# A change to a kernel

A Trainium2 kernel in raw Bass. Each change is traced through the code before it is run; then its result is given, and at the end why.

## The inputs

From the reference program:

~~~python
kernel_name = 'mk_hybrid_d1_jaxref_r8_65fd55'
~~~

The reference program's inputs, by name, type and shape:

~~~text
L0_attn_a_x: float32 [4, 1024, 128]
L0_attn_a_conv_w: float32 [128, 1, 4]
L0_attn_a_conv_b: float32 [128]
L0_attn_a_qk_w: float32 [256, 128]
L0_attn_a_v_w: float32 [256, 128]
L0_attn_a_g_w: float32 [256, 128]
L0_attn_a_g_b: float32 [256]
L0_attn_a_o_w: float32 [128, 256]
L0_attn_a_ln_g: float32 [128]
L0_attn_a_ln_b: float32 [128]
L0_attn_a_freqs: float32 [16, 16]
L0_attn_a_gamma: float32 [16, 1, 1]
L0_attn_b_Wq: float32 [128, 128]
L0_attn_b_Wk: float32 [128, 128]
L0_attn_b_Wv: float32 [128, 128]
L0_attn_b_Wo: float32 [128, 128]
L0_ffn_wqkv: float32 [2, 128, 1536]
L0_ffn_q_scale: float32 [2, 64]
L0_ffn_k_scale: float32 [2, 64]
L0_ffn_wo: float32 [2, 512, 128]
L0_ffn_ln_g: float32 [2, 128]
L0_ffn_ln_b: float32 [2, 128]
L0_ffn_w1: float32 [2, 128, 682]
L0_ffn_b1: float32 [2, 682]
L0_ffn_w2: float32 [2, 341, 128]
L0_ffn_b2: float32 [2, 128]
~~~

## The kernel

This version passes the check below. Parts that the changes do not touch are left out, as marked.

~~~python
import math
from contextlib import ExitStack
import concourse.bass as bass
from concourse import mybir
P = 128
NB, T = 4, 1024
NT = T // P
PAD = 4
EPS = 1e-5
F32 = mybir.dt.float32
BF16 = mybir.dt.bfloat16
ALU = mybir.AluOpType
ACT = mybir.ActivationFunctionType
AX_X = mybir.AxisListType.X
DEPTH = 2
NH, DH = 8, 64
INNER = NH * DH
NPAIR = NH // 2
WIN = 64
# ... lines 20 to 23 left out
QUAD = 4
NQ = NH // QUAD
NSTEP = NB * NQ
LAG = 3
PR = 4
CT = 2
TABLES = 1 + 10 * CT + 2
BH, BD = 16, 8
BG = 4
# ... lines 33 to 38 stand in the diff
    def at(self, g, k):
        return g * self.per + (self.credit + k)
def allocators(nc, ctx, prefix):
    def sb(name, shape, dt=F32):
        return ctx.enter_context(nc.sbuf_tensor(prefix + name, shape, dt))
    def ps(name, shape, dt=F32):
        return ctx.enter_context(nc.psum_tensor(prefix + name, shape, dt))
    def sem(name):
        return nc.alloc_semaphore(prefix + name)
    return sb, ps, sem
class Norm:
    def __init__(self, sem, keep, chunks, banks, dst, rs, sq):
        self.keep, self.chunks, self.banks = keep, chunks, banks
        self.dst, self.rs, self.sq = dst, rs, sq
# ... lines 53 to 75 left out
    def scalar(self, act):
        for c in range(self.chunks + 1):
            if c < self.chunks:
# ... lines 79 to 81 left out
                act.activation(self.sq[:, c % 2, :], self.dst(c), ACT.Square).then_inc(self.s_squared, 1)
            if c >= 1:
                v = c - 1
                act.wait_ge(self.s_var, v + 1)
                act.activation(self.rs(v), self.banks[2 + v % 2][:, :], ACT.Ln,
                               bias=self.keep["eps"][:, :]).then_inc(self.s_ln, 1)
        for c in range(self.chunks):
            act.wait_ge(self.s_ln, self.chunks)
            act.activation(self.rs(c), self.rs(c), ACT.Exp, scale=-0.5).then_inc(self.s_rstd, 1)
# ... lines 91 to 98 left out
def half_columns(buffer, pad=0):
    return lambda c: buffer[:, c // 2, pad + c % 2 * 512:pad + (c % 2 + 1) * 512]
def ffn_stage(nc, d, keep, stage):
    X, ident = keep["X"], keep["ident"]
    with nc.cleanup_on_exit(), ExitStack() as ctx:
        sb, ps, sem = allocators(nc, ctx, f"ffn{stage}_")
# ... lines 105 to 107 left out
        Wo = sb("Wo", [P, NPAIR, P])
# ... lines 109 to 112 left out
        QS = sb("QS", [P, 2, DH])
        rope = sb("rope", [P, 2, NT, 2, DH])
# ... lines 115 to 117 left out
        SQ = sb("SQ", [P, 2, NH, DH])
# ... lines 119 to 122 left out
        T1 = sb("T1", [P, 2, 2, NH, DH])
# ... lines 124 to 129 left out
        NM = sb("NM", [P, PR, QUAD])
        DEN = sb("DEN", [P, PR, QUAD])
        RDEN = sb("RDEN", [P, PR, QUAD])
        PB = sb("PB", [P, PR, QUAD, P])
        PT = sb("PT", [P, 2, QUAD, P])
# ... lines 135 to 142 left out
        norm = Norm(sem, keep, NB * T // 512, [proj_ps[0], proj_ps[1], score_ps[0], score_ps[1]],
                    dst=half_columns(Y[:, 0], PAD), rs=half_columns(U, PAD),
                    sq=T1[:, 0, :, :, :].rearrange("p c h k -> p c (h k)"))
        s_const, s_attn_w, s_mlp_w, s_zero, s_pads, s_scaled, s_added = (
            sem(n) for n in ("const", "attn_w", "mlp_w", "zero", "pads", "scaled", "added"))
        s_half = sem("half")
        count = lambda name, per, credit=0: Count(sem(name), per, credit)
# ... lines 150 to 158 left out
        scores, negmax, probs = count("scores", NSTEP, NSTEP), count("negmax", NSTEP), count("probs", NSTEP, 2)
        rden, normed = count("rden", NSTEP), count("normed", NSTEP)
# ... lines 161 to 169 left out
        PROJ_USE = [("q", 2), ("k", 2), ("v", 2), ("qt", 1), ("kt", 1)]
# ... lines 171 to 175 left out
        def wait_proj_bank(pe, kind, b, g):
            step, place = divmod(proj_use(kind, b) - 2, len(PROJ_USE))
            was, ahead = PROJ_USE[place]
# ... lines 179 to 190 left out
        def groups(eng, enter, attention, quad, mlp, mlp_at=MLP_AT):
# ... lines 192 to 236 left out
        def cols(t, late=0):
# ... lines 238 to 240 left out
        def _(sp):
# ... lines 242 to 257 left out
        def _(pe):
# ... lines 259 to 268 left out
            def attention(name, n, g, t, l):
                if name in ("proj_qk", "proj_v"):
# ... lines 271 to 274 left out
                    for c, kind in ((0, "q"), (1, "k")) if name == "proj_qk" else ((2, "v"),):
                        wait_proj_bank(pe, kind, b, g)
                        done = v_proj if kind == "v" else qk_proj
# ... lines 278 to 616 left out
def attn_a_stage(nc, d, keep):
    X, ident = keep["X"], keep["ident"]
    with nc.cleanup_on_exit(), ExitStack() as ctx:
        sb, ps, sem = allocators(nc, ctx, "attn_a_")
        XIN = sb("XIN", [P, NB * NT, P])
        XN = sb("XN", [P, NB, PAD + T])
        Wq, Wv, Wg = sb("Wq", [P, CT, P]), sb("Wv", [P, CT, P]), sb("Wg", [P, CT, P])
        Wo = sb("Wo", [P, CT, P])
# ... lines 625 to 635 left out
        ones = sb("ones", [P, T])
        shift = sb("shift", [P, 1])
        XC = sb("XC", [P, T])
        SQ = sb("SQ", [P, T])
# ... lines 640 to 646 left out
        RS = sb("RS", [P, NB, T])
        bank = [ps(f"bank{i}", [P, 512]) for i in range(8)]
# ... lines 649 to 655 left out
        s_x, s_w, s_xt, s_xe, s_zero, s_tab, s_gp, s_trig, s_sin, s_gamma, s_angle = (
            sem(n) for n in ("x", "w", "xt", "xe", "zero", "tab", "gp", "trig", "sin", "gamma", "angle"))
        count = lambda name, per, credit=0: Count(sem(name), per, credit)
# ... lines 659 to 661 left out
        q_ready, kcos, decayed, av, avg, summed, scaled, out_ready = (
            count(n, 1, 1) for n in ("q_ready", "kcos", "decayed", "av", "avg", "summed", "scaled", "out_ready"))
        conv = count("conv", 4)
        o_mm, o_read = count("o_mm", 1, 1), count("o_read", 1, 1)
        s_gained, s_added = sem("gained"), sem("added")
# ... lines 667 to 669 left out
        def _(sp):
# ... lines 671 to 676 left out
        def _(pool):
# ... lines 678 to 697 left out
        def _(pe):
# ... lines 699 to 740 left out
        def _(act):
# ... lines 742 to 751 left out
            def halves(dst, banks, func, **more):
# ... lines 753 to 772 left out
        def _(dve):
# ... lines 774 to 803 left out
            for c in range(CT):
                ang_c = cos[:, c, :]
                def done(ins):
                    nonlocal k
                    k += 1
                    ins.then_inc(s_trig, 1)
                    dve.wait_ge(s_trig, k)
# ... lines 811 to 828 left out
            with dve.Fori(0, NB) as b:
# ... lines 830 to 843 left out
                for c in range(CT):
# ... lines 845 to 848 left out
                    dve.tensor_tensor(Q[:, PAD:PAD + T], RAW[:, :], RN[:, :], ALU.mult).then_inc(q_ready.sem, 1)
# ... lines 850 to 863 left out
                    dve.tensor_tensor(A[:, :], A[:, :], G[:, :], ALU.mult).then_inc(avg.sem, 1)
# ... lines 865 to 868 left out
                    dve.tensor_tensor(M[:, :], M[:, :], rdecay[:, c, :], ALU.mult).then_inc(scaled.sem, 1)
                    dve.wait_ge(scaled.sem, scaled.at(n, 1))
# ... lines 871 to 873 left out
                    dve.tensor_tensor(OUT[:, c, :], M[:, :], Q[:, PAD:PAD + T], ALU.mult).then_inc(out_ready.sem, 1)
# ... lines 875 to 878 left out
                last.then_inc(o_read.sem, 1)
            end.vector(dve)
            for c in range(end.chunks):
                dve.wait_ge(end.s_out, c + 1)
                x = X[:, c * 512:(c + 1) * 512]
                dve.scalar_tensor_tensor(out=x, in0=end.dst(c), scalar=lg[:, 0:1], in1=x,
                                         op0=ALU.mult, op1=ALU.add).then_inc(s_gained, 1)
                dve.wait_ge(s_gained, c + 1)
                dve.tensor_scalar(x, x, lb[:, :], None, ALU.add).then_inc(s_added, 1)
            dve.wait_ge(s_added, end.chunks)
def wait(eng, sem, value):
    if not isinstance(value, int) or value > 0:
        eng.wait_ge(sem, value)
def attn_b_stage(nc, d, keep):
    X = keep["X"]
    with nc.cleanup_on_exit(), ExitStack() as ctx:
        sb, ps, sem = allocators(nc, ctx, "attn_b_")
        XN = sb("XN", [P, NB, T])
        XB = sb("XB", [P, T])
        W = sb("W", [P, 4, P])
        Wv, Wo = sb("Wv", [P, P]), sb("Wo", [P, P])
        rope = sb("rope", [P, 4, T])
        causal = sb("causal", [P, 2, P], BF16)
# ... lines 902 to 960 stand in the diff
                work(b)
        def chunk_keys(i, c):
            return c * 512, min((c + 1) * 512, (i + 1) * P)
        block = ctx.enter_context(nc.Block())
        @block.sync
        def _(sp):
            for i, n in enumerate(("WqT", "WqpT", "WkT", "WkpT")):
                sp.dma_start(W[:, i, :], d[n]).then_inc(s_w, 16)
            sp.dma_start(Wv[:, :], d["WvT"]).then_inc(s_w, 16)
# ... lines 970 to 977 stand in the diff
                    sp.dma_start(qk_dram[w][:, bass.ds(b * P, P), :].rearrange("a c t -> c a t"), RP[:, w, :, :])\
                      .then_inc(s_parts_out[w], 16)
# ... lines 980 to 1032 stand in the diff
                for w in range(4):
                    wait(pe, turned.sem, turned.at(b, w - 1))
                    for h in range(2):
                        last = pe.matmul(s2_ps[w % 2][:, h * 512:(h + 1) * 512], W[:, w, :],
                                         XB[:, h * 512:(h + 1) * 512], start=True, stop=True)
                    last.then_inc(ab_mm.sem, 1)
                wait(pe, v_copied.sem, v_copied.at(b, 0))
                for t in range(NT):
                    last = pe.matmul(s1_ps[t // 4][:, t % 4 * P:(t % 4 + 1) * P], XB[:, t * P:(t + 1) * P], Wv[:, :],
                                     start=True, stop=True)
                last.then_inc(v_mm.sem, 1)
# ... lines 1044 to 1125 stand in the diff
            def split(b):
                for w in range(2):
                    act.wait_ge(rsum.sem, rsum.at(b, w + 1))
                    wait(act, s_parts_out[w], 16 * b)
                    act.activation(RP[:, w, 0, :], R[:, :], ACT.Copy).then_inc(p1.sem, 1)
# ... lines 1131 to 1164 stand in the diff
                        wait(dve, p3.sem, p3.at(b, 0))
                    for i, dst in enumerate((T1, T2)):
                        dve.wait_ge(ab_mm.sem, ab_mm.at(b, 2 * w + i + 1))
                        wait(dve, rsum.sem, rsum.at(b, w))
                        for h in range(2):
                            half = slice(h * 512, (h + 1) * 512)
                            last = dve.tensor_tensor(dst[:, half], s2_ps[i][:, half], rope[:, 2 * w + i, half], ALU.mult)
                        last.then_inc(turned.sem, 1)
                    dve.wait_ge(turned.sem, turned.at(b, 2 * w + 2))
                    wait(dve, p3.sem, p3.at(b, w))
                    dve.tensor_tensor(R[:, :], T1[:, :], T2[:, :], ALU.add).then_inc(rsum.sem, 1)
                    dve.wait_ge(p1.sem, p1.at(b, w + 1))
                    dve.wait_ge(rsum.sem, rsum.at(b, w + 1))
                    dve.tensor_tensor(R[:, :], R[:, :], RP[:, w, 0, :], ALU.subtract).then_inc(r1.sem, 1)
                    dve.wait_ge(p2.sem, p2.at(b, w + 1))
                    dve.wait_ge(r1.sem, r1.at(b, w + 1))
                    dve.tensor_tensor(RP[:, w, 2, :], R[:, :], RP[:, w, 1, :], ALU.subtract).then_inc(p3.sem, 1)
                dve.wait_ge(v_mm.sem, v_mm.at(b, 1))
                for g in range(BH // BG):
# ... lines 1184 to 1264 stand in the diff
        sb, ps, sem = allocators(nc, ctx, "out_")
        O = sb("O", [P, NB * NT, P])
        bank = [ps(f"bank{i}", [P, 512]) for i in range(4)]
        s_turned, s_copied, s_stored = sem("turned"), sem("copied"), sem("stored")
# ... lines 1269 to 1271 left out
        def _(pe):
            for n in range(N):
                if n >= 4:
                    pe.wait_ge(s_copied, n - 3)
                for i in range(4):
                    at = (4 * n + i) * P
                    last = pe.transpose(bank[n % 4][:, i * P:(i + 1) * P], X[:, at:at + P], ident[:, :])
                last.then_inc(s_turned, 1)
        @block.vector
        def _(dve):
            for n in range(N):
                dve.wait_ge(s_turned, n + 1)
                dve.tensor_copy(O[:, 4 * n:4 * n + 4, :].rearrange("p t c -> p (t c)"), bank[n % 4][:, :])\
                   .then_inc(s_copied, 1)
        @block.sync
        def _(sp):
            for n in range(N):
                sp.wait_ge(s_copied, n + 1)
                b, t = n // 2, n % 2 * 4
                sp.dma_start(out[b, t * P:(t + 4) * P, :].rearrange("(t p) c -> p t c", p=P),
                             O[:, 4 * n:4 * n + 4, :]).then_inc(s_stored, 16)
            sp.wait_ge(s_stored, 16 * N)
def network(nc, d, out):
    part = lambda name: {k[len(name) + 1:]: v for k, v in d.items() if k.startswith(name + "_")}
    shared = part("shared")
    with ExitStack() as ctx:
        sb = lambda name, shape, dt=F32: ctx.enter_context(nc.sbuf_tensor(name, shape, dt))
        keep = {"X": sb("X", [P, NB * T]), "ident": sb("ident", [P, P]), "identb": sb("identb", [P, P], BF16),
# ... lines 1300 to 1314 left out
def xpos_tables(np):
    half = np.arange(0, DH, 2, dtype=np.float32)
# ... lines 1317 to 1320 left out
    scale = base[None, :] ** ((t - T // 2) / (WIN // 2)).astype(np.float64)[:, None]
# ... lines 1322 to 1335 left out
def kernel(**inputs):
# ... lines 1337 to 1345 left out
    arrays = {
        "shared_ident": np.eye(P, dtype=np.float32),
        "shared_identb": np.eye(P, dtype=np.float32).astype(bf16),
        "shared_mean": np.full((P, P), 1.0 / P, np.float32),
        "shared_centre": (np.eye(P) - 1.0 / P).astype(np.float32),
        "shared_eps": np.full((P, 1), EPS, np.float32),
        "attn_a_x": a["attn_a_x"],
        "attn_a_pos": np.arange(T, dtype=np.float32).reshape(1, T),
        "attn_a_shift": np.full((P, 1), 10 * math.log(2), np.float32),
        "attn_a_heads16": np.kron(np.eye(P // 16), np.ones((16, 16))).astype(np.float32),
# ... lines 1356 to 1363 left out
        "attn_a_g_b": tiles(a["attn_a_g_b"]),
        "attn_a_ln_g": column(a["attn_a_ln_g"]),
        "attn_a_ln_b": column(a["attn_a_ln_b"]),
        "ffn_band": band_masks(np).astype(bf16),
# ... lines 1368 to 1373 stand in the diff
        "attn_b_WkpT": a["attn_b_Wk"][pairs].T,
        "attn_b_WvT": a["attn_b_Wv"].T,
        "attn_b_WoT": a["attn_b_Wo"].T,
    }
    chunked = lambda v: np.concatenate([v, np.zeros(v.shape[:-1] + (NHC * HC - HID_DIM,), v.dtype)], -1)\
# ... lines 1379 to 1390 left out
    for name, value in arrays.items():
        feeds[f"in_{name}_dram"] = np.ascontiguousarray(value)
        d[name] = nc.dram_tensor(f"in_{name}_dram", value.shape, mybir.dt.from_np(value.dtype),
                                 kind="ExternalInput").ap()
# ... lines 1395 to 1397 left out
~~~

## The check

Each version is built for the chip and then run in the instruction-level simulator with its race detector on. The run must end, and the outputs must be finite and agree with the reference within bounds. A version can fail by a data race, a semaphore race, a deadlock, NaN or inf, wrong values, a read of memory that it has not written, or a refusal by the build. The simulator fills memory that was never written with NaN and refuses most reads of bytes that still belong to an earlier tile.

## Change 1, to the kernel above

~~~diff
--- before.py
+++ after.py
@@ -33,6 +33,9 @@
 NG = NB * BH // BG
 PARTS = 3
 KS9 = PARTS * PARTS * BD
+VCOLS = 32
+RING = 3
+TURN_SLOT = 5
 class Count:
     def __init__(self, sem, per, credit=0):
         self.sem, self.per, self.credit = sem, per, credit
@@ -902,59 +905,77 @@
         T1, T2 = sb("T1", [P, T]), sb("T2", [P, T])
         R = sb("R", [P, T])
         RP = sb("RP", [P, 2, PARTS, T], BF16)
-        VB = sb("VB", [P, NG, NT, BG, BD + 1])
-        VQ = sb("VQ", [P, BG, NT, BD + 1])
-        QS = sb("QS", [KS9 + PARTS, BG, T], BF16)
-        KS = sb("KS", [KS9 + PARTS, BG, T], BF16)
-        ones = sb("ones", [PARTS, BG, T], BF16)
-        NX = sb("NX", [P, 2, 2, NT])
-        NM = sb("NM", [P, 2, NT])
-        NP = sb("NP", [P, 2, PARTS, NT], BF16)
-        NR = sb("NR", [P, 2, NT])
-        zeros = sb("zeros", [P, NT])
-        MT = sb("MT", [PARTS * NT, 2, P], BF16)
-        PT = sb("PT", [P, 4, T])
-        OS = sb("OS", [BD + 1, 2, T])
-        OA = sb("OA", [P, 2, T])
-        DA = sb("DA", [P, 2, T])
-        DEN = sb("DEN", [P, NB * BH * T // P])
+        VB = sb("VB", [P, NG, NT, BG, BD])
+        VQ = sb("VQ", [P, 2, BG, NT, VCOLS])
+        QS = sb("QS", [KS9 + PARTS, RING, BG, T], BF16)
+        KS = sb("KS", [KS9 + PARTS, RING, BG, T], BF16)
+        NX = sb("NX", [P, 2, 2, BG, NT])
+        NM = sb("NM", [P, 2, BG * NT])
+        NP = sb("NP", [P, 2, PARTS, BG * NT], BF16)
+        NR = sb("NR", [P, 2, BG * NT])
+        zeros = sb("zeros", [P, BG * NT])
+        MT = sb("MT", [PARTS * BG * NT, 2, P], BF16)
+        PT = sb("PT", [P, 2, BG, T])
+        OS = sb("OS", [P, 2, T])
+        OA, DA = rope[:, 0:2, :], rope[:, 2:4, :]
         s1_ps = [ps(f"s1_{i}", [P, 512]) for i in range(2)]
         o_ps = [ps(f"o_{i}", [P, 512]) for i in range(2)]
         s2_ps = [ps(f"s2_{i}", [P, 1024]) for i in range(2)]
         qk_dram = nc.dram_tensor("attn_b_qk_parts", (2, PARTS, NB * P, T), BF16, kind="Internal").ap()
-        o_dram = nc.dram_tensor("attn_b_o", (NB * BH, BD + 1, T), F32, kind="Internal").ap()
-        rden_dram = nc.dram_tensor("attn_b_rden", (P, NB * BH * T // P), F32, kind="Internal").ap()
         norm = Norm(sem, keep, NB * T // 512, [o_ps[0], o_ps[1], s1_ps[0], s1_ps[1]], dst=half_columns(XN),
-                    rs=half_columns(PT), sq=T1[:, :].rearrange("p (a t) -> p a t", a=2))
-        s_w, s_set, s_zeros = sem("w"), sem("set"), sem("zeros")
+                    rs=half_columns(PT[:, 0]), sq=T1[:, :].rearrange("p (a t) -> p a t", a=2))
+        s_w, s_set, vq_set = sem("w"), sem("set"), sem("vq_set")
         count = lambda name, per: Count(sem(name), per)
         xb, ab_mm, v_mm = count("xb", 1), count("ab_mm", 4), count("v_mm", 1)
         turned, rsum, p1, r1, p2, p3 = (count("rotated", 4), count("rsum", 2), count("p1", 2), count("r1", 2),
                                         count("p2", 2), count("p3", 2))
         s_parts_out = [sem("q_out"), sem("k_out")]
         v_copied = count("v_copied", 1)
-        UNITS = 13
-        TURN = 3
-        s_load = [sem(f"load{h}") for h in range(BG)]
-        s_rows = [sem(f"rows{h}") for h in range(BG)]
-        s_stored = [sem(f"stored{i}") for i in range(2)]
-        s1_mm, s1_read = count("s1_mm", UNITS * BG), count("s1_read", UNITS * BG)
-        parts = count("parts", 4 * BG)
-        maxima = count("maxima", BG)
-        s2_mm, probs, pv = count("s2_mm", NT * BG), count("probs", NT * BG), count("pv", NT * BG)
-        vq, o_read = count("vq", BG), count("o_read", 2 * BG)
-        s_back = [sem("back0"), sem("back1")]
-        s_den = sem("den")
-        s_rden, s_scaled, s_out_mm, s_added = sem("rden"), sem("scaled"), sem("out_mm"), sem("added")
-        CHUNKS = [(i, c) for i in reversed(range(NT)) for c in range(i // 4 + 1)]
-        SLOTS = [1, 1, 1, 1, 1, 1, 2, 2, 2, 1]
-        assert len(CHUNKS) == UNITS - 1 and sum(SLOTS) == UNITS
-        def over_groups(eng, step, last=NG):
-            for h in range(BG):
-                step(0, h, True, h >= 1, h >= 2)
-            with eng.Fori(1, last) as n:
-                for h in range(BG):
-                    step(n, h, True, True, True)
+        s_load = [sem(f"load{i}") for i in range(RING)]
+        s_rows = [sem(f"rows{i}") for i in range(2)]
+        s_back = [[sem(f"back{half}_{i}") for i in range(2)] for half in range(2)]
+        s1_mm, s1_read, maxima, parts = sem("s1_mm"), sem("s1_read"), sem("maxima"), sem("parts")
+        s2_mm, probs, pv, vq = sem("s2_mm"), sem("probs"), sem("pv"), sem("vq")
+        o_read = [sem("o_read0"), sem("o_read1")]
+        s_rden, s_scaled, s_added = sem("rden"), sem("scaled"), sem("added")
+        SETS, LOADS, WLOADS = 3, 6 * BG, 8 + RING
+        def max_heads(i, c):
+            pack = BG if (i, c) in ((0, 0), (4, 1)) else 2 if (i, c) in ((1, 0), (5, 1)) else 1
+            return [(g, pack) for g in range(0, BG, pack)]
+        def max_group(n, slot):
+            m = n + 1 if slot <= TURN_SLOT - 1 else n + 2
+            return m if 0 <= m < NG else None
+        def max_units(slot):
+            i = NT - 1 - slot
+            return [(i, c, g, pack) for c in range(i // 4 + 1) for g, pack in max_heads(i, c)]
+        def exp_heads(j):
+            pack = 1 if j < 4 else 2 if j < 6 else BG
+            return [(g, pack) for g in range(0, BG, pack)]
+        def final_step(b):
+            return min(4 * b + 5, NG)
+        s1_at, s2_at, pv_at = {}, {}, {}
+        for n in range(-2, NG + 1):
+            for slot in range(NT):
+                m = max_group(n, slot)
+                if m is not None:
+                    for i, c, g, pack in max_units(slot):
+                        s1_at[m, i, c, g] = len(s1_at)
+                if slot == TURN_SLOT and 0 <= n + 1 < NG:
+                    s1_at["turn", n + 1] = len(s1_at)
+                if 0 <= n < NG:
+                    for g, pack in exp_heads(slot):
+                        s2_at[n, slot, g] = len(s2_at)
+                    for half in range(slot // 4, 2):
+                        pv_at[n, slot, half] = len(pv_at)
+            for b in range(NB):
+                if n == final_step(b):
+                    for half in range(2):
+                        s1_at["out", b, half] = len(s1_at)
+        def last_max(m):
+            i, c, g, pack = max_units(TURN_SLOT - 1)[-1]
+            return s1_at[m, i, c, g]
+        def last_exp(n, j):
+            return s2_at[n, j, exp_heads(j)[-1][0]]
         def over_sequences(eng, work):
             work(0)
             with eng.Fori(1, NB) as b:
@@ -970,8 +991,9 @@
             sp.dma_start(rope[:, :, :], d["rope"]).then_inc(s_w, 16)
             sp.dma_start(causal[:, :, :], d["causal"]).then_inc(s_w, 16)
             sp.dma_start(Wo[:, :], d["WoT"]).then_inc(s_w, 16)
-            sp.wait_ge(s_set, 1)
-            sp.dma_start(KS[KS9:KS9 + PARTS, :, :], ones[:, :, :]).then_inc(s_w, 16)
+            for k in range(RING):
+                sp.dma_start(KS[KS9:KS9 + PARTS, k, :, :], d["ones"].unsqueeze(1).broadcast_to([PARTS, BG, T]))\
+                  .then_inc(s_w, 16)
             def store_parts(b):
                 for w in range(2):
                     sp.wait_ge(p3.sem, p3.at(b, w + 1))
@@ -980,53 +1002,50 @@
             over_sequences(sp, store_parts)
             for w in range(2):
                 sp.wait_ge(s_parts_out[w], 16 * NB)
-            def load(n, h):
-                rows = bass.ds(n * (BG * BD) + h * BD, BD)
-                for a in range(PARTS):
-                    at = slice(a * PARTS * BD, (a + 1) * PARTS * BD)
-                    q = qk_dram[0][a, rows, :].unsqueeze(0).broadcast_to([PARTS, BD, T])
-                    k = qk_dram[1][:, rows, :]
-                    sp.dma_start(QS[at, h, :], q).then_inc(s_load[h], 16)
-                    sp.dma_start(KS[at, h, :], k).then_inc(s_load[h], 16)
-            for h in range(BG):
-                load(0, h)
-            def step(n, h, s1, turn, s2, ahead=True):
-                k = (h - 1) % BG
-                if turn:
-                    sp.wait_ge(s1_read.sem, s1_read.at(n, UNITS * h + TURN + 1))
-                    sp.dma_start(QS[KS9:KS9 + PARTS, k, :], MT[:, k % 2, :]).then_inc(s_rows[k], 16)
-                if s2:
-                    k = (h - 2) % BG
-                    if ahead:
-                        sp.wait_ge(s2_mm.sem, s2_mm.at(n, NT * (h - 1)))
-                        load(n + (h - 2 - k) // BG + 1, k)
-                    sp.wait_ge(o_read.sem, o_read.at(n, 2 * (h - 1)))
-                    sp.dma_start(o_dram[bass.ds(n * BG + h - 2, 1), :, :].rearrange("a e t -> (a e) t"),
-                                 OS[:, h % 2, :]).then_inc(s_stored[h % 2], 16)
-            over_groups(sp, step, NG - 1)
-            for h in range(BG):
-                step(NG - 1, h, True, True, True, ahead=h < 2)
-            step(NG, 0, False, True, True, ahead=False)
-            step(NG, 1, False, False, True, ahead=False)
-            for i in range(2):
-                sp.wait_ge(s_stored[i], 16 * NG * BG // 2)
-            spread = lambda a: a.rearrange("a e (k t) -> a (e k) t", k=2)
-            sp.dma_start(DEN[:, :], spread(o_dram[:, BD:BD + 1, :])).then_inc(s_den, 16)
-            for b in range(2):
-                sp.dma_start(OA[:, b, :], o_dram[b * BH:(b + 1) * BH, 0:BD, :]).then_inc(s_back[b], 16)
-            sp.wait_ge(s_rden, 1)
-            sp.dma_start(rden_dram, DEN[:, :]).then_inc(s_den, 16)
-            sp.wait_ge(s_den, 32)
-            for b in range(NB):
+            def load(m):
+                for g in range(BG):
+                    rows = slice((m * BG + g) * BD, (m * BG + g + 1) * BD)
+                    for a in range(PARTS):
+                        at = slice(a * PARTS * BD, (a + 1) * PARTS * BD)
+                        q = qk_dram[0][a, rows, :].unsqueeze(0).broadcast_to([PARTS, BD, T])
+                        k = qk_dram[1][:, rows, :]
+                        sp.dma_start(QS[at, m % RING, g, :], q).then_inc(s_load[m % RING], 16)
+                        sp.dma_start(KS[at, m % RING, g, :], k).then_inc(s_load[m % RING], 16)
+            def store_out(n, half):
+                b = n // 4
+                sp.wait_ge(o_read[half], n + 1)
                 if b >= 2:
-                    sp.wait_ge(s_out_mm, b - 1)
-                    sp.dma_start(OA[:, b % 2, :], o_dram[b * BH:(b + 1) * BH, 0:BD, :]).then_inc(s_back[b % 2], 16)
-                rows = rden_dram[2 * b * BH:2 * (b + 1) * BH, :].rearrange("(a k) t -> a (k t)", k=2)
-                sp.dma_start(DA[:, b % 2, :], rows.unsqueeze(1).broadcast_to([BH, BD, T])).then_inc(s_back[b % 2], 16)
+                    sp.wait_ge(s1_mm, s1_at["out", b - 2, half] + 1)
+                else:
+                    sp.wait_ge(turned.sem, 4 * NB)
+                cols = slice(half * 512, (half + 1) * 512)
+                for g in range(BG):
+                    to = slice(n % 4 * 32 + g * BD, n % 4 * 32 + (g + 1) * BD)
+                    sp.dma_start(OA[to, b % 2, cols], OS[32 * g:32 * g + BD, n % 2, cols])\
+                      .then_inc(s_back[half][b % 2], 16)
+                    sp.dma_start(DA[to, b % 2, cols], OS[32 * g + BD:32 * g + 2 * BD, n % 2, cols])\
+                      .then_inc(s_back[half][b % 2], 16)
+            def rows(m):
+                sp.wait_ge(s1_read, s1_at["turn", m] + 1)
+                sp.dma_start(QS[KS9:KS9 + PARTS, m % RING, :, :].rearrange("a g t -> a (g t)"), MT[:, m % 2, :])\
+                  .then_inc(s_rows[m % 2], 16)
+            for m in range(RING):
+                load(m)
+            rows(0)
+            for n in range(NG):
+                if n >= 1:
+                    store_out(n - 1, 1)
+                store_out(n, 0)
+                if n + 1 < NG:
+                    rows(n + 1)
+                if n + RING < NG:
+                    sp.wait_ge(s2_mm, last_exp(n, NT - 1) + 1)
+                    load(n + RING)
+            store_out(NG - 1, 1)
         @block.tensor
         def _(pe):
             norm.tensor(pe, lambda c: X[:, c * 512:(c + 1) * 512])
-            pe.wait_ge(s_w, 16 * 9)
+            pe.wait_ge(s_w, 16 * WLOADS)
             pe.wait_ge(norm.s_out, norm.chunks)
             def project(b):
                 pe.wait_ge(xb.sem, xb.at(b, 1))
@@ -1044,82 +1063,97 @@
             over_sequences(pe, project)
             pe.wait_ge(v_copied.sem, NB)
             pe.wait_ge(turned.sem, 4 * NB)
-            def max_unit(n, h, u):
-                i, c = CHUNKS[u if u < TURN else u - 1]
+            def max_unit(m, i, c, g, pack):
+                k = s1_at[m, i, c, g]
                 lo, hi = chunk_keys(i, c)
-                bank = s1_ps[(UNITS * h + u) % 2]
-                wait(pe, s1_read.sem, s1_read.at(n, UNITS * h + u - 1))
+                width = hi - lo
+                bank = s1_ps[k % 2]
+                wait(pe, s1_read, k - 1)
                 diagonal = hi == (i + 1) * P
                 if diagonal:
-                    pe.matmul(bank[:, hi - lo - P:hi - lo], keep["identb"][:, :], causal[:, 0, :], start=True,
+                    at = bank[:, 0:pack * width].rearrange("p (q w) -> p q w", q=pack)[:, :, width - P:width]
+                    pe.matmul(at, keep["identb"][:, :], causal[:, 0:1, :].broadcast_to([P, pack, P]), start=True,
                               stop=True)
-                pe.matmul(bank[:, 0:hi - lo], QS[0:KS9, h, i * P:(i + 1) * P], KS[0:KS9, h, lo:hi],
-                          start=not diagonal, stop=True, skip_group_check=True).then_inc(s1_mm.sem, 1)
-            def turn_unit(n, h):
-                bank = s1_ps[(UNITS * h + TURN) % 2]
-                k = (h - 1) % BG
-                wait(pe, s1_read.sem, s1_read.at(n, UNITS * h + TURN - 1))
-                pe.wait_ge(parts.sem, parts.at(n, 4 * h))
-                pe.matmul(bank[0:PARTS * NT, 0:P], NP[:, k % 2, :, :].rearrange("p a i -> p (a i)"),
-                          keep["identb"][:, :], start=True, stop=True).then_inc(s1_mm.sem, 1)
-            def exp_unit(n, h, j):
-                k = (h - 2) % BG
+                for q in range(pack):
+                    last = pe.matmul(bank[:, q * width:(q + 1) * width], QS[0:KS9, m % RING, g + q, i * P:(i + 1) * P],
+                                     KS[0:KS9, m % RING, g + q, lo:hi], start=not diagonal, stop=True,
+                                     skip_group_check=True)
+                last.then_inc(s1_mm, 1)
+            def turn_unit(m):
+                k = s1_at["turn", m]
+                pe.wait_ge(s1_read, k - 1)
+                pe.wait_ge(parts, 4 * (m + 1))
+                pe.matmul(s1_ps[k % 2][0:PARTS * BG * NT, 0:P], NP[:, m % 2, :, :].rearrange("p a i -> p (a i)"),
+                          keep["identb"][:, :], start=True, stop=True).then_inc(s1_mm, 1)
+            def exp_unit(n, j, g, pack):
+                k = s2_at[n, j, g]
                 width = T - j * P
-                bank = s2_ps[j % 2]
-                wait(pe, probs.sem, probs.at(n, NT * (h - 2) + j - 1))
+                pitch = T // pack if j < 7 else P
+                bank = s2_ps[k % 2]
+                wait(pe, probs, k - 1)
+                if (j, g) == (0, 0):
+                    pe.wait_ge(s_rows[n % 2], 16 * (n // 2 + 1))
+                each = max(1, 512 // pitch)
+                for q in range(0, pack, each):
+                    at = bank[:, q * pitch:q * pitch + each * min(pitch, 512)]\
+                        .rearrange("p (q w) -> p q w", q=each)[:, :, 0:P]
+                    pe.matmul(at, keep["identb"][:, :], causal[:, 1:2, :].broadcast_to([P, each, P]), start=True,
+                              stop=True)
+                for q in range(pack):
+                    for lo in range(0, width, 512):
+                        hi = min(width, lo + 512)
+                        last = pe.matmul(bank[:, q * pitch + lo:q * pitch + hi],
+                                         KS[:, n % RING, g + q, j * P:(j + 1) * P],
+                                         QS[:, n % RING, g + q, j * P + lo:j * P + hi], start=lo > 0, stop=True,
+                                         skip_group_check=True)
+                last.then_inc(s2_mm, 1)
+            def value_block(n, j, half):
                 if j == 0:
-                    pe.wait_ge(s_rows[k], 16 * (n + 1 + (h - 2 - k) // BG))
-                pe.matmul(bank[:, 0:P], keep["identb"][:, :], causal[:, 1, :], start=True, stop=True)
-                for lo in range(0, width, 512):
-                    hi = min(width, lo + 512)
-                    last = pe.matmul(bank[:, lo:hi], KS[:, k, j * P:(j + 1) * P], QS[:, k, j * P + lo:j * P + hi],
-                                     start=lo > 0, stop=True, skip_group_check=True)
-                last.then_inc(s2_mm.sem, 1)
-            def value_unit(n, h, j):
-                k = (h - 2) % BG
-                if j == 0:
-                    wait(pe, o_read.sem, o_read.at(n, 2 * (h - 2)))
-                    pe.wait_ge(vq.sem, vq.at(n, h - 1))
-                pe.wait_ge(probs.sem, probs.at(n, NT * (h - 2) + j + 1))
-                for half in range(j // 4, 2):
-                    lo, hi = max(j * P, half * 512), (half + 1) * 512
-                    last = pe.matmul(o_ps[half][0:BD + 1, lo - half * 512:512], VQ[:, k, j, :],
-                                     PT[:, j % 4, lo - j * P:hi - j * P], start=(j == 0), stop=(j % 4 == 3),
-                                     skip_group_check=True)
-                last.then_inc(pv.sem, 1)
-            def step(n, h, s1, turn, s2):
-                if s1:
-                    pe.wait_ge(s_load[h], 96 * (n + 1))
-                elif h == 0:
-                    pe.wait_ge(s1_read.sem, s1_read.at(n, 0))
-                    pe.sem_inc(s1_mm.sem, TURN)
-                u = 0
-                for slot, units in enumerate(SLOTS):
-                    if s2 and slot < NT:
-                        exp_unit(n, h, slot)
-                    for u in range(u, u + units):
-                        if u == TURN:
-                            if turn:
-                                turn_unit(n, h)
-                            elif s1:
-                                pe.wait_ge(s1_read.sem, s1_read.at(n, u))
-                                pe.sem_inc(s1_mm.sem, 1)
-                        elif s1:
-                            max_unit(n, h, u)
-                    u += 1
-                    if s2 and slot >= 2:
-                        value_unit(n, h, slot - 2)
-            over_groups(pe, step)
-            step(NG, 0, False, True, True)
-            step(NG, 1, False, False, True)
-            for b in range(NB):
-                pe.wait_ge(s_scaled, b + 1)
-                if b >= 2:
-                    pe.wait_ge(s_added, b - 1)
-                for h in range(2):
-                    last = pe.matmul(s2_ps[b % 2][:, h * 512:(h + 1) * 512], Wo[:, :],
-                                     OA[:, b % 2, h * 512:(h + 1) * 512], start=True, stop=True)
-                last.then_inc(s_out_mm, 1)
+                    wait(pe, o_read[half], n)
+                    pe.wait_ge(vq, n + 1)
+                pe.wait_ge(probs, last_exp(n, j) + 1)
+                lo, hi = max(j * P, half * 512), (half + 1) * 512
+                for g in range(BG):
+                    last = pe.matmul(o_ps[half][VCOLS * g:VCOLS * (g + 1), lo - half * 512:512], VQ[:, n % 2, g, j, :],
+                                     PT[:, j % 2, g, lo - j * P:hi - j * P], start=(j == 0),
+                                     stop=(j == 4 * half + 3), skip_group_check=True)
+                last.then_inc(pv, 1)
+            def output_unit(b, half):
+                k = s1_at["out", b, half]
+                wait(pe, s1_read, k - 1)
+                pe.wait_ge(s_scaled, 2 * b + half + 1)
+                pe.matmul(s1_ps[k % 2][:, :], Wo[:, :], OA[:, b % 2, half * 512:(half + 1) * 512],
+                          start=True, stop=True).then_inc(s1_mm, 1)
+            def step(n):
+                for slot in range(NT):
+                    m = max_group(n, slot)
+                    scores = [] if m is None else max_units(slot)
+                    if m is not None and slot == TURN_SLOT and n < 0 or (n, slot) == (-1, 0):
+                        pe.wait_ge(s_load[m % RING], 16 * LOADS)
+                    elif m is not None and slot == TURN_SLOT:
+                        pe.wait_ge(s_load[m % RING], 16 * LOADS * (m // RING + 1))
+                    heads = exp_heads(slot) if 0 <= n < NG else []
+                    v, j = (n, slot - 1) if slot else (n - 1, NT - 1)
+                    halves = list(range(j // 4, 2)) if 0 <= v < NG else []
+                    for k, (g, pack) in enumerate(heads):
+                        exp_unit(n, slot, g, pack)
+                        for unit in scores[len(scores) * k // len(heads):len(scores) * (k + 1) // len(heads)]:
+                            max_unit(m, *unit)
+                        if k == len(heads) // 2 - 1 and len(halves) == 2:
+                            value_block(v, j, halves[0])
+                    if not heads:
+                        for unit in scores:
+                            max_unit(m, *unit)
+                    if slot == TURN_SLOT and 0 <= n + 1 < NG:
+                        turn_unit(n + 1)
+                    if halves:
+                        value_block(v, j, halves[-1])
+                for b in range(NB):
+                    if n == final_step(b):
+                        for half in range(2):
+                            output_unit(b, half)
+            for n in range(-2, NG + 1):
+                step(n)
         @block.scalar
         def _(act):
             norm.scalar(act)
@@ -1131,34 +1165,39 @@
                     act.wait_ge(r1.sem, r1.at(b, w + 1))
                     act.activation(RP[:, w, 1, :], R[:, :], ACT.Copy).then_inc(p2.sem, 1)
             over_sequences(act, split)
-            def step(n, h, s1, turn, s2):
-                if not s2:
-                    return
-                def copy_out(half):
-                    act.wait_ge(pv.sem, pv.at(n, NT * (h - 2) + 4 * half + 4))
-                    if half == 0:
-                        wait(act, s_stored[h % 2], 32 * n + 16 * (h // 2 - 1))
-                    act.activation(OS[:, h % 2, half * 512:(half + 1) * 512], o_ps[half][0:BD + 1, :], ACT.Copy)\
-                       .then_inc(o_read.sem, 1)
+            def copy_out(n, half):
+                act.wait_ge(pv, pv_at[n, 4 * half + 3, half] + 1)
+                if n >= 2:
+                    b = (n - 2) // 4
+                    act.wait_ge(s_back[half][b % 2], 32 * BG * (4 * (b // 2) + (n - 2) % 4 + 1))
+                act.activation(OS[:, n % 2, half * 512:(half + 1) * 512], o_ps[half][:, :], ACT.Copy)\
+                   .then_inc(o_read[half], 1)
+            def exp_unit(n, j, g, pack):
+                k = s2_at[n, j, g]
+                width = T - j * P
+                pitch = T // pack if j < 7 else P
+                act.wait_ge(s2_mm, k + 1)
+                if g == 0 and (n, j) >= (0, 2):
+                    v, i = (n, j - 2) if j >= 2 else (n - 1, j + 6)
+                    act.wait_ge(pv, pv_at[v, i, 1] + 1)
+                act.activation(PT[:, j % 2, g:g + pack, 0:width],
+                               s2_ps[k % 2][:, 0:pack * pitch].rearrange("p (q w) -> p q w", q=pack)[:, :, 0:width],
+                               ACT.Exp).then_inc(probs, 1)
+            for n in range(NG):
                 for j in range(NT):
-                    width = T - j * P
-                    act.wait_ge(s2_mm.sem, s2_mm.at(n, NT * (h - 2) + j + 1))
-                    wait(act, pv.sem, pv.at(n, NT * (h - 2) + j - 3))
-                    act.activation(PT[:, j % 4, 0:width], s2_ps[j % 2][:, 0:width], ACT.Exp).then_inc(probs.sem, 1)
-                    if j == 6:
-                        copy_out(0)
-                copy_out(1)
-            over_groups(act, step)
-            step(NG, 0, False, True, True)
-            step(NG, 1, False, False, True)
+                    for g, pack in exp_heads(j):
+                        exp_unit(n, j, g, pack)
+                        if (j, g) == (1, 0) and n >= 1:
+                            copy_out(n - 1, 1)
+                        if (j, g) == (5, 0):
+                            copy_out(n, 0)
+            copy_out(NG - 1, 1)
         @block.vector
         def _(dve):
-            dve.memset(ones[:, :, :], 1.0).then_inc(s_set, 1)
-            dve.memset(NX[:, :, 1, 0:4], 3e38).then_inc(s_set, 1)
+            dve.memset(NX[:, :, 1, :, 0:4], 3e38).then_inc(s_set, 1)
             norm.vector(dve)
-            dve.wait_ge(s_w, 16 * 9)
-            dve.wait_ge(s_set, 2)
-            dve.wait_ge(s_zeros, 2)
+            dve.wait_ge(s_w, 16 * WLOADS)
+            dve.wait_ge(s_set, SETS)
             def rotate(b):
                 for w in range(2):
                     if w == 0:
@@ -1184,81 +1223,111 @@
                     for half in range(2):
                         v = s1_ps[half][:, :].rearrange("p (t g h e) -> p t g h e", t=4, g=BH // BG, h=BG)[:, :, g]
                         last = dve.tensor_copy(
-                            VB[:, bass.ds(b * (BH // BG) + g, 1), 4 * half:4 * half + 4, :, 0:BD]
+                            VB[:, bass.ds(b * (BH // BG) + g, 1), 4 * half:4 * half + 4, :, :]
                             .rearrange("p a t h e -> p (a t) h e"), v)
                 last.then_inc(v_copied.sem, 1)
             over_sequences(dve, rotate)
             dve.wait_ge(v_copied.sem, NB)
-            def step(n, h, s1, turn, s2):
-                if s1:
-                    wait(dve, pv.sem, pv.at(n, NT * (h - 3)))
-                    dve.tensor_copy(VQ[:, h, :, :], VB[:, bass.ds(n, 1), :, h, :].rearrange("p a t e -> p (a t) e"))\
-                       .then_inc(vq.sem, 1)
-                    wait(dve, parts.sem, parts.at(n, 4 * (h - 1)))
-                elif h == 0:
-                    dve.wait_ge(s1_mm.sem, s1_mm.at(n, TURN))
-                    dve.sem_inc(s1_read.sem, TURN)
-                for u in range(UNITS):
-                    bank = s1_ps[(UNITS * h + u) % 2]
-                    if u == TURN:
-                        if turn:
-                            k = (h - 1) % BG
-                            dve.wait_ge(s1_mm.sem, s1_mm.at(n, UNITS * h + u + 1))
-                            o = (h - 3) % BG
-                            wait(dve, s_rows[o], 16 * (n + 1 + (h - 3 - o) // BG))
-                            dve.tensor_copy(MT[:, k % 2, :], bank[0:PARTS * NT, 0:P]).then_inc(s1_read.sem, 1)
-                        elif s1:
-                            dve.wait_ge(s1_mm.sem, s1_mm.at(n, u + 1))
-                            dve.sem_inc(s1_read.sem, 1)
-                    elif s1:
-                        i, c = CHUNKS[u if u < TURN else u - 1]
-                        lo, hi = chunk_keys(i, c)
-                        dve.wait_ge(s1_mm.sem, s1_mm.at(n, UNITS * h + u + 1))
-                        dve.tensor_reduce(NX[:, h % 2, c, i:i + 1], bank[:, 0:hi - lo], AX_X, ALU.max, negate=True)\
-                           .then_inc(s1_read.sem, 1)
-                if s1:
-                    dve.wait_ge(s1_read.sem, s1_read.at(n, UNITS * (h + 1)))
-                    dve.tensor_tensor(NM[:, h % 2, :], NX[:, h % 2, 0, :], NX[:, h % 2, 1, :], ALU.min)\
-                       .then_inc(maxima.sem, 1)
-            over_groups(dve, step)
-            step(NG, 0, False, True, True)
-            dve.wait_ge(s_den, 16)
-            dve.reciprocal(DEN[:, :], DEN[:, :]).then_inc(s_rden, 1)
-            for b in range(NB):
-                dve.wait_ge(s_back[b % 2], 32 * (b // 2 + 1))
-                dve.tensor_tensor(OA[:, b % 2, :], OA[:, b % 2, :], DA[:, b % 2, :], ALU.mult).then_inc(s_scaled, 1)
-                dve.wait_ge(s_out_mm, b + 1)
-                x = X[:, b * T:(b + 1) * T]
-                for h in range(2):
-                    x = X[:, b * T + h * 512:b * T + (h + 1) * 512]
-                    last = dve.tensor_tensor(x, s2_ps[b % 2][:, h * 512:(h + 1) * 512], x, ALU.add)
-                last.then_inc(s_added, 1)
-            dve.wait_ge(s_added, NB)
+            def max_unit(m, i, c, g, pack):
+                k = s1_at[m, i, c, g]
+                lo, hi = chunk_keys(i, c)
+                dve.wait_ge(s1_mm, k + 1)
+                dve.tensor_reduce(NX[:, m % 2, c, g:g + pack, i],
+                                  s1_ps[k % 2][:, 0:pack * (hi - lo)].rearrange("p (q w) -> p q w", q=pack),
+                                  AX_X, ALU.max, negate=True).then_inc(s1_read, 1)
+            def maximum(m):
+                i = m % 2
+                dve.wait_ge(s1_read, last_max(m) + 1)
+                if m >= 2:
+                    dve.wait_ge(parts, 4 * (m - 1))
+                nx = lambda c: NX[:, i, c, :, :].rearrange("p g t -> p (g t)")
+                dve.tensor_tensor(NM[:, i, :], nx(0), nx(1), ALU.min).then_inc(maxima, 1)
+            def turn_unit(m):
+                k = s1_at["turn", m]
+                dve.wait_ge(s1_mm, k + 1)
+                if m >= 2:
+                    dve.wait_ge(s_rows[m % 2], 16 * (m // 2))
+                dve.tensor_copy(MT[:, m % 2, :], s1_ps[k % 2][0:PARTS * BG * NT, 0:P]).then_inc(s1_read, 1)
+            def denominators(b, lo, hi):
+                half = lo // 512
+                dve.wait_ge(s_back[half][b % 2], 2 * 16 * BG * 4 * (b // 2 + 1))
+                dve.reciprocal(DA[:, b % 2, lo:hi], DA[:, b % 2, lo:hi]).then_inc(s_rden, 1)
+            def scale(b, half):
+                cols = slice(half * 512, (half + 1) * 512)
+                dve.wait_ge(s_rden, 4 * b + 2 * half + 2)
+                dve.tensor_tensor(OA[:, b % 2, cols], OA[:, b % 2, cols], DA[:, b % 2, cols], ALU.mult)\
+                   .then_inc(s_scaled, 1)
+            def output_unit(b, half):
+                k = s1_at["out", b, half]
+                dve.wait_ge(s1_mm, k + 1)
+                x = X[:, b * T + half * 512:b * T + (half + 1) * 512]
+                dve.tensor_tensor(x, s1_ps[k % 2][:, :], x, ALU.add).then_inc(s1_read, 1)
+            for n in range(-2, NG + 1):
+                closing = [b for b in range(NB - 1) if n == final_step(b)]
+                for slot in range(NT):
+                    m = max_group(n, slot)
+                    if m is not None:
+                        for unit in max_units(slot):
+                            max_unit(m, *unit)
+                        if slot == TURN_SLOT - 1:
+                            maximum(m)
+                    if slot == TURN_SLOT and 0 <= n + 1 < NG:
+                        turn_unit(n + 1)
+                    for b in closing:
+                        if 1 <= slot <= 4:
+                            denominators(b, 256 * (slot - 1), 256 * slot)
+                        if slot in (5, 6):
+                            scale(b, slot - 5)
+                    if n == NG - 1 and slot == 6:
+                        denominators(NB - 1, 0, 256)
+                        denominators(NB - 1, 256, 512)
+                        scale(NB - 1, 0)
+                if n == NG:
+                    denominators(NB - 1, 512, 768)
+                    denominators(NB - 1, 768, 1024)
+                    scale(NB - 1, 1)
+                for b in range(NB):
+                    if n == final_step(b):
+                        for half in range(2):
+                            output_unit(b, half)
+            dve.wait_ge(s1_read, len(s1_at))
         @block.gpsimd
         def _(pool):
-            pool.memset(VB[:, :, :, :, :], 1.0).then_inc(s_zeros, 1)
-            pool.memset(zeros[:, :], 0.0).then_inc(s_zeros, 1)
+            pool.memset(zeros[:, :], 0.0).then_inc(s_set, 1)
+            pool.memset(VQ[:, :, :, :, :], 0.0).then_inc(vq_set, 1)
+            pool.wait_ge(vq_set, 1)
+            pool.memset(VQ[:, :, :, :, BD:2 * BD], 1.0).then_inc(s_set, 1)
             pool.wait_ge(norm.s_out, norm.chunks)
             def fetch(b):
                 wait(pool, v_mm.sem, v_mm.at(b, 0))
                 pool.tensor_copy(XB[:, :], XN[:, bass.ds(b, 1), :].rearrange("p a t -> p (a t)")).then_inc(xb.sem, 1)
             over_sequences(pool, fetch)
-            pool.wait_ge(s_zeros, 2)
-            def step(n, h, s1, turn, s2):
-                i = h % 2
-                pool.wait_ge(maxima.sem, maxima.at(n, h + 1))
-                wait(pool, s1_mm.sem, s1_mm.at(n, UNITS * (h - 1) + TURN + 1))
+            pool.wait_ge(s_set, SETS)
+            pool.wait_ge(v_copied.sem, NB)
+            def values(m):
+                if m >= 2:
+                    pool.wait_ge(pv, pv_at[m - 2, NT - 1, 1] + 1)
+                pool.tensor_copy(VQ[:, m % 2, :, :, 0:BD].rearrange("p h t e -> p t h e"), VB[:, m, :, :, :])\
+                    .then_inc(vq, 1)
+            def offsets(m):
+                i = m % 2
+                pool.wait_ge(maxima, m + 1)
+                if m >= 2:
+                    pool.wait_ge(s1_mm, s1_at["turn", m - 2] + 1)
                 nm, nr = NM[:, i, :], NR[:, i, :]
                 part = lambda a: NP[:, i, a, :]
-                done = lambda k: pool.wait_ge(parts.sem, parts.at(n, 4 * h + k))
-                pool.tensor_tensor(part(0), nm, zeros[:, :], ALU.add).then_inc(parts.sem, 1)
-                done(1)
-                pool.tensor_tensor(nr, nm, part(0), ALU.subtract).then_inc(parts.sem, 1)
-                done(2)
-                pool.tensor_tensor(part(1), nr, zeros[:, :], ALU.add).then_inc(parts.sem, 1)
-                done(3)
-                pool.tensor_tensor(part(2), nr, part(1), ALU.subtract).then_inc(parts.sem, 1)
-            over_groups(pool, step)
+                pool.tensor_tensor(part(0), nm, zeros[:, :], ALU.add).then_inc(parts, 1)
+                pool.wait_ge(parts, 4 * m + 1)
+                pool.tensor_tensor(nr, nm, part(0), ALU.subtract).then_inc(parts, 1)
+                pool.wait_ge(parts, 4 * m + 2)
+                pool.tensor_tensor(part(1), nr, zeros[:, :], ALU.add).then_inc(parts, 1)
+                pool.wait_ge(parts, 4 * m + 3)
+                pool.tensor_tensor(part(2), nr, part(1), ALU.subtract).then_inc(parts, 1)
+            values(0)
+            for m in range(NG):
+                offsets(m)
+                if m + 1 < NG:
+                    values(m + 1)
 def output_stage(nc, out, keep):
     X, ident = keep["X"], keep["ident"]
     with nc.cleanup_on_exit(), ExitStack() as ctx:
@@ -1368,6 +1437,7 @@
         "ffn_rope": xpos_tables(np),
         "attn_b_causal": causal_masks(np).astype(bf16),
         "attn_b_rope": rope_tables(np),
+        "attn_b_ones": np.ones((PARTS, T), np.float32).astype(bf16),
         "attn_b_WqT": a["attn_b_Wq"].T,
         "attn_b_WqpT": a["attn_b_Wq"][pairs].T,
         "attn_b_WkT": a["attn_b_Wk"].T,
~~~

### Trace

1. Hunks in order.
- Constants: `VCOLS = 32`, `RING = 3`, `TURN_SLOT = 5`.
- Buffers: VQ gains two slots and 32 columns, QS/KS get a ring of 3, and NX/NM/NP/NR/MT hold four heads. PT is `[P, 2, BG, T]`, OS is `[P, 2, T]`, and OA/DA become views of `rope`. `o_dram` and `rden_dram` go.
- Semaphores: `s_back[half][b % 2]`, `s_load` by ring, `s_rows` by parity, single counters elsewhere. Tables `s1_at`, `s2_at`, `pv_at` number the units.
- SP: ones come from DRAM; `load`, `store_out`, `rows`.
- PE: packed max and exp units, value blocks at partitions 32g, output units in s1 banks.
- ACT: `copy_out`, packed exp. DVE: packed reduces, reciprocal, scale. Pool: VQ fill and offsets.
- Host: `attn_b_ones`.

2. Setup counts. `s_set` gets the NX memset, the zeros memset and the VQ ones memset: 3 = `SETS`. `s_w` gets four W, Wv, rope, causal, Wo and 3 ring fills: 11 = `8 + RING`. `d["ones"]` is bf16 [3,1024], broadcast to [3,4,1024], and fed under that name. The VQ overlap of zeros and ones is ordered by `pool.wait_ge(vq_set, 1)`.

3. Space in KiB per partition: X 16, XN 16, XB 4, weights 3, rope 16, causal 0.5, T1/T2/R 12, RP 12, VB 16, VQ 8, QS and KS 48, PT 32, OS 8, small ones about 2. That is about 194, plus the constants of `keep`; some of those lines are left out. About 208 are usable, so space is likely enough.

4. Is every score row covered? NG = 16. `max_group` gives group m its i = 2,1,0 at step m-2 slots 5..7 and i = 7..3 at step m-1 slots 0..4. Units per group: 8+8+6+5+4+4+2+1 = 38, plus one turn. PE slices `scores` in table order and then turns; DVE does the same. `wait(pe, s1_read, k - 1)` frees bank k%2. Numbers agree on n = -2 (slots 5..7 of group 0), n = 0 and n = 16 (only the output units remain).

5. Packed PSUM. (1,0) with pack 2: the mask matmul with start sets columns 128:256 and 384:512 and clears the other bits of the bank. The score matmuls without start then add on the mask and overwrite elsewhere, as the Trainium skill's PSUM page states for a clear bit. Exp j=6: pitch 256, `each` 2, two masks in two banks; j=7: pitch 128, `each` 4, one bank; j=0: the second half starts its own bank. Values: four heads write quadrants 32g; `start=(j == 0)` covers all 512 columns of each half, and starts do not cross quadrants. All 128 partitions of `o_ps` are written before `o_ps[half][:, :]` is copied, since VQ columns 16..31 are zero.

6. Turn layout: NP columns are a*32 + g*8 + t, MT rows are the same, and the row DMA unrolls 3×4096 in that order. MT reuse waits for `s_rows[m % 2]` at 16*(m//2). `rows(n+1)` overwrites the ring slot of group n-2, whose last exp SP awaited before `load(n + RING)` in iteration n-2. `load` itself waits for `last_exp(n, NT - 1) + 1`. Each ring semaphore's earlier 384 is fully consumed by PE before the next load on it.

7. PT and pv: exp (n,j) waits for `pv_at[v, i, 1] + 1` of the block two back; PE issues it at slot j-1, so there is no cycle. Value blocks come out in half order 0, 1, like the table. `value_block(n,0,1)` needs `o_read[1] >= n`; ACT does copy_out(n-1,1) after exp (n,1,0), which PE has issued by then. The VQ refill of m waits for pv of (m-2,7,1).

8. NX, NM and NP: `maximum(m)` waits for parts 4(m-1), `offsets(m)` for the turn m-2. NX of group m is first rewritten after DVE's wait for turn m-2, which PE issued after Pool consumed maxima. These reuses close.

9. OA and DA lie on rope; `sp.wait_ge(turned.sem, 4 * NB)` puts the rope reads first, and for b >= 2 the output matmul of b-2 is awaited. Denominators wait for 512*(b//2+1), which is every store of that batch on that semaphore so far. Full totals are sound there.

10. OS reuse. Does the copy of group n know that the store of n-2 is finished? `act.wait_ge(s_back[half][b % 2], 32 * BG * (4 * (b // 2) + (n - 2) % 4 + 1))`. For n = 2, half 0: b = 0, value 128. store_out(0,0) issues 8 DMAs of 16 each, 128. store_out(1,0) issues 8 more on the same `s_back[0][0]`, reading OS slot 1.

11. Can store 1 be in flight by then? SP issues store_out(1,0) after `sp.wait_ge(o_read[half], n + 1)`, that is o_read[0] >= 2, from copy_out(1,0). That copy has n < 2 and waits for no store. SP has no wait on `s_back` at all. Exp (2,0,0) needs `rows(2)`, which SP issues after store_out(1,0), and copy_out(2,0) stands after exp (2,5,0). So both batches of increments are always issued before the wait at 128.

12. Does the queue order them? Both go on SP. The Trainium skill's DMA page says completion is not FIFO per issuing engine, and that with two DMAs in flight on one semaphore the later one's early increments can fill the count. So 128 can be reached with part of store 0 still reading OS[:, 0, 0:512], and copy_out(2,0) then overwrites it. Nothing else orders that store: the denominators wait for 512 only at step 5.

13. The same holds for half 1 and for n = 3, 4, 6, 7, 8 and so on. At n = 5 the value is 512, the batch's whole total, and group 4 stores on the other parity, so that one is clean. `s_rows` by parity and `s_load` by ring do not have the fault: their next use follows the consumer's wait.

14. Weighing. Arithmetic, banks, ring and progress all close on the printed lines. The one open place is the wait in `copy_out`: a partial count on a semaphore that two unordered groups of DMAs raise. It is present on every schedule as a missing order, and it is a semaphore fault before it is a data one. The remaining doubt is whether the detector treats DMAs of one queue as ordered; then the version would pass. The forecast is a semaphore race at `s_back`.

Verdict before the run: it fails with a semaphore race (chance of passing: 36 in 100).

### Result

The version failed with a semaphore race.

~~~text
SemaphoreRace: Activation (I-10824) waits for semaphore $127 attn_b_back0_0 >= 128, which can be met by SP (I-5403) (incremented it to 16), SP (I-5404) (incremented it to 32), SP (I-5405) (incremented it to 48), SP (I-5406) (incremented it to 64), SP (I-5407) (incremented it to 80), SP (I-5408) (incremented it to 96), SP (I-5409) (incremented it to 112), SP (I-5410) (incremented it to 128) and also by SP (I-5450) (incremented it to 144), SP (I-5451) (incremented it to 160), SP (I-5452) (incremented it to 176), SP (I-5453) (incremented it to 192), SP (I-5454) (incremented it to 208), SP (I-5455) (incremented it to 224), SP (I-5456) (incremented it to 240), SP (I-5457) (incremented it to 256): on hardware the wait may pass after either.
~~~

## Trying a fix

Steps 10 to 13 found this fault. The message's Activation wait for attn_b_back0_0 >= 128 is copy_out(2, 0); SP's I-5403 to I-5410 are store_out(0, 0), and I-5450 to I-5457 are store_out(1, 0). Neighbouring groups need separate semaphores, chosen by OS parity.

~~~diff
--- before.py
+++ after.py
@@ -1023,7 +1023,7 @@
                     to = slice(n % 4 * 32 + g * BD, n % 4 * 32 + (g + 1) * BD)
                     sp.dma_start(OA[to, b % 2, cols], OS[32 * g:32 * g + BD, n % 2, cols])\
-                      .then_inc(s_back[half][b % 2], 16)
+                      .then_inc(s_back[half][n % 2], 16)
                     sp.dma_start(DA[to, b % 2, cols], OS[32 * g + BD:32 * g + 2 * BD, n % 2, cols])\
-                      .then_inc(s_back[half][b % 2], 16)
+                      .then_inc(s_back[half][n % 2], 16)
             def rows(m):
                 sp.wait_ge(s1_read, s1_at["turn", m] + 1)
@@ -1169,6 +1169,5 @@
                 act.wait_ge(pv, pv_at[n, 4 * half + 3, half] + 1)
                 if n >= 2:
-                    b = (n - 2) // 4
-                    act.wait_ge(s_back[half][b % 2], 32 * BG * (4 * (b // 2) + (n - 2) % 4 + 1))
+                    act.wait_ge(s_back[half][n % 2], 32 * BG * (n // 2))
                 act.activation(OS[:, n % 2, half * 512:(half + 1) * 512], o_ps[half][:, :], ACT.Copy)\
                    .then_inc(o_read[half], 1)
@@ -1251,5 +1250,6 @@
             def denominators(b, lo, hi):
                 half = lo // 512
-                dve.wait_ge(s_back[half][b % 2], 2 * 16 * BG * 4 * (b // 2 + 1))
+                for i in range(2):
+                    dve.wait_ge(s_back[half][i], 32 * BG * 2 * (b + 1))
                 dve.reciprocal(DA[:, b % 2, lo:hi], DA[:, b % 2, lo:hi]).then_inc(s_rden, 1)
             def scale(b, half):
~~~

copy_out(n) now counts every store of its parity up to group n - 2, and store_out(n) follows that copy through o_read. Each batch gives 256 per parity, so denominators waits for 256 * (b + 1) on both; groups 4b + 4 and 4b + 5 raise them only after copy_out has awaited those same counts. Semaphore number, space and progress stay the same. The remaining risk is a second fault in the large rewrite that the first one hid. Chance of passing: 82 in 100.

The patched version passed the check.

The run confirms the patched version under the check; it was not run on a chip. The patch cures the fault: one counter per half and OS slot. It keeps the change and the two-slot overlap of copies with stores, and gives up only the single `denominators` wait, now two. The three hunks passed together, so none is proven alone. The printed lines show no other wait to mend.

## Why change 1 failed

The deciding rule is in the Trainium skill's DMA page: two DMAs in flight on one semaphore can fill each other's count. Before the change each OS slot had its own semaphore, `s_stored[h % 2]`, so the store of the other slot could not supply the count.

A chip could be harmed. Each store DMA moves 8 partitions and so uses 8 engines, and SP posts the other 8 of its 16 counts at once. The 16 DMAs of two groups can therefore bring the count to 128 before all rows are read, and ACT may then overwrite rows still to be read. This was not run on a chip.

The trace in hindsight. The forecast was right, and by the real cause; steps 10 to 12 decided it.

Step 13's list recounts correctly: n = 5 gives 512, the whole batch. Step 4's "only the output units remain" holds for the s1 banks alone; at n = 16 PE also issues `value_block(15, 7, 1)`. Step 3 rested partly on left-out constants. Step 1's "single counters elsewhere" passes over `o_read`, which is a pair, one semaphore per half; nothing later rests on that.

The result settles step 14's doubt: for these DMAs the detector did not take issue order on SP's queue as an order of their semaphore increments. The closed steps on space, banks and ring fit the patched version, which leaves those lines alone.

To carry over. When stores from alternating buffer slots share a semaphore, check for each partial-count wait that guards one slot's reuse whether the other slot's DMAs can already be in flight on it. The wait is safe if every increment that it does not count is ordered after the wait, or after the increments that it counts; a semaphore per slot is one way to get that order.
